# A change to a kernel

A Trainium2 kernel in Tile for eight cores. Each change is traced through the code before it is run; then its result is given, and at the end why.

## The inputs

From the reference program:

~~~python
kernel_name = 'mk_vit_tower_postln_d1_tok_img512_r4_fbab72'
~~~

The reference program's inputs, by name, type and shape, before any split over the cores:

~~~text
x: bfloat16 [64, 84, 84, 3]
L0_tok_conv_w: bfloat16 [16, 16, 15, 128]
L0_tok_conv_b: bfloat16 [128]
L0_tok_gamma: bfloat16 [128]
L0_tok_beta: bfloat16 [128]
L0_tok_dense_w: bfloat16 [128, 128]
L0_tok_dense_b: bfloat16 [128]
L0_attn_K1_w: bfloat16 [128, 128]
L0_attn_K1_b: bfloat16 [128]
L0_attn_Q1_w: bfloat16 [128, 128]
L0_attn_K2_w: bfloat16 [128, 128]
L0_attn_K2_b: bfloat16 [128]
L0_attn_Q2_w: bfloat16 [128, 128]
L0_attn_V_w: bfloat16 [128, 128]
L0_attn_lambda_q1: bfloat16 [8, 1]
L0_attn_lambda_k1: bfloat16 [8, 1]
L0_attn_lambda_q2: bfloat16 [8, 1]
L0_attn_lambda_k2: bfloat16 [8, 1]
L0_attn_gn_w: bfloat16 [128]
L0_attn_gn_b: bfloat16 [128]
L0_attn_out_w: bfloat16 [128, 128]
L0_attn_out_b: bfloat16 [128]
L0_ffn_gfc1_w: bfloat16 [128, 128]
L0_ffn_gfc1_b: bfloat16 [128]
L0_ffn_gfc2_w: bfloat16 [8, 128]
L0_ffn_gfc2_b: bfloat16 [8]
L0_ffn_W1: bfloat16 [512, 128]
L0_ffn_b1: bfloat16 [512]
L0_ffn_W2: bfloat16 [128, 512]
L0_ffn_b2: bfloat16 [128]
L0_ffn_ln_g: bfloat16 [128]
L0_ffn_ln_b: bfloat16 [128]
L0_ffn_tv_W1: bfloat16 [8, 512, 128]
L0_ffn_tv_b1: bfloat16 [8, 512]
L0_ffn_tv_W2: bfloat16 [8, 128, 512]
L0_ffn_tv_b2: bfloat16 [8, 128]
L0_ffn_tv_ln_g: bfloat16 [8, 128]
L0_ffn_tv_ln_b: bfloat16 [8, 128]
~~~

## The kernel

This version passes the check below.

~~~python
import contextlib
import concourse.bass as bass
from concourse import mybir
from concourse.libnrt import PhysicalAddress
from concourse.replica_groups import logical_to_physical_core_id
from concourse.kernels.custom_comms.operand import get_peer_info
BF = mybir.dt.bfloat16
F32 = mybir.dt.float32
ACT = mybir.ActivationFunctionType
ALU = mybir.AluOpType
AX = mybir.AxisListType
def input_shard_spec():
    c8 = ("core_a", "core_b", "hbm")
    return {"x": (c8, None, None, None), "L0_ffn_tv_W1": (c8, None, None), "L0_ffn_tv_W2": (c8, None, None)}
def _t(h):
    return h[tuple(slice(None) for _ in h.shape)]
def _d(h, offset, dims):
    return bass.AP(_t(h).tensor, offset, [list(d) for d in dims])
def kernel(tc, ins, outs):
    nc = tc.nc
    I = lambda n: ins[n]
    out = outs[0]
    with tc.sbuf_pool(name="sb", bufs=1) as sb, tc.psum_pool(name="ps", bufs=1) as ps:
        ncnt = [0]
        def S(shape, dt, name):
            return sb.tile(shape, dt, name=name)
        def PB(bank, shape, dt, name):
            ncnt[0] += 1
            return ps.tile(shape, dt, name=f"{name}_{ncnt[0]}", offset=2048 * bank)
        def after(*ins):
            es = contextlib.ExitStack()
            for i in ins:
                es.enter_context(tc.issue_after(i.ins))
            return es
        nc.scalar.preload_act_table_set("natural_log_exp_and_others")
        xt = S([40, 5 + 18 * 252], BF, "xt")
        onesq = S([128, 512], BF, "onesq")
        nc.vector.memset(onesq[:], 1.0)
        nc.vector.memset(xt[0:8, 0:257], 0.0)
        wc = S([128, 2, 5, 384], BF, "wc")
        nc.sync.dma_start(out=xt[8:40, 2:4541], in_=_d(I("x"), 15 * 252 - 3, [[4032, 4], [21168, 8], [1, 4539]]))
        nc.sync.dma_start(out=xt[0:8, 257:4541], in_=_d(I("x"), 0, [[21168, 8], [1, 4284]]))
        wb = S([96, 5, 384], BF, "wb")
        for h in range(2):
            nc.sync.dma_start(
                out=wc[:, h, :, :],
                in_=_d(I("L0_tok_conv_w"), h * 128 * 1920, [[1920, 128], [1, 1920]]),
            )
        nc.sync.dma_start(out=wb[:], in_=_d(I("L0_tok_conv_w"), 5 * 16 * 1920, [[1920, 96], [1, 1920]]))
        xq = S([40, 2, 18, 54], BF, "xq")
        xqc = S([40, 3 * 972 + 64], BF, "xqc")
        nc.vector.memset(xqc[:, 2916:2980], 0.0)
        wrm = PB(7, [128, 512], F32, "wrm")
        for i in range(8):
            nc.tensor.matmul(wrm[:], onesq[:, 0:128], onesq[:], start=True, stop=True)
        ident = S([128, 128], BF, "ident")
        nc.gpsimd.memset(ident[:], 1.0)
        nc.gpsimd.affine_select(out=ident[:], in_=ident[:], compare_op=ALU.is_equal, fill=0.0, base=0,
                                pattern=[[-1, 128]], channel_multiplier=1)
        PBASE = 56
        pm = S([128, 336], BF, "pm")
        nc.vector.memset(pm[:], 0.0)
        nc.vector.tensor_copy(
            pm[:, PBASE:PBASE + 144].rearrange("p (a b) -> p a b", a=8)[:, :, 0:16],
            ident[:].rearrange("p (a b) -> p a b", a=8),
        )
        zt = S([128, 8, 32], BF, "zt")
        qt = [S([128, 8, 32], BF, f"qt{g}") for g in range(2)]
        vbd = S([128, 8, 2, 4, 16], BF, "vbd")
        at = [S([128, 2, 2, 4, 32], BF, f"at{T}") for T in range(2)]
        nc.vector.memset(zt[:], 0.0)
        for g in range(2):
            nc.vector.memset(qt[g][:], 0.0)
        nc.vector.memset(vbd[:], 0.0)
        for T in range(2):
            nc.vector.memset(at[T][:], 0.0)
        vec = S([8, 128], BF, "vec")
        for i, n in enumerate(["L0_tok_dense_b", "L0_attn_out_b", "L0_tok_conv_b", "L0_tok_gamma", "L0_tok_beta",
                               "L0_attn_gn_w", "L0_attn_gn_b", "L0_ffn_gfc1_b"]):
            nc.gpsimd.dma_start(out=vec[i:i + 1, :], in_=_d(I(n), 0, [[128, 1], [1, 128]]))
        wn = S([128, 8, 128], BF, "wn")
        wnames = ["L0_attn_Q1_w", "L0_attn_Q2_w", "L0_attn_K1_w", "L0_attn_K2_w", "L0_attn_V_w", "L0_attn_out_w", "L0_ffn_gfc1_w"]
        dw = S([128, 128], BF, "dw")
        nc.sync.dma_start(out=dw[:], in_=_t(I("L0_tok_dense_w")))
        for i, n in enumerate(wnames):
            nc.sync.dma_start(out=wn[:, i, :], in_=_t(I(n)))
        nc.sync.dma_start(out=wn[0:8, 7, :], in_=_t(I("L0_ffn_gfc2_w")))
        w1n = S([128, 2, 4, 128], BF, "w1n")
        w2n = S([128, 2, 512], BF, "w2n")
        nc.sync.dma_start(out=w1n[:, 0, :, :], in_=_d(I("L0_ffn_tv_W1"), 0, [[512, 128], [1, 512]]))
        nc.sync.dma_start(out=w2n[:, 0, :], in_=_d(I("L0_ffn_tv_W2"), 0, [[512, 128], [1, 512]]))
        nc.sync.dma_start(out=w1n[:, 1, :, :], in_=_d(I("L0_ffn_W1"), 0, [[512, 128], [1, 512]]))
        nc.sync.dma_start(out=w2n[:, 1, :], in_=_t(I("L0_ffn_W2")))
        cen = S([128, 128], BF, "cen")
        nc.gpsimd.tensor_scalar_add(cen[:], ident[:], -1.0 / 128.0)
        kbrow = S([1, 8, 2, 16], BF, "kbrow")
        for m, n in enumerate(["L0_attn_K1_b", "L0_attn_K2_b"]):
            nc.gpsimd.dma_start(out=kbrow[:, :, m, :], in_=_d(I(n), 0, [[128, 1], [16, 8], [1, 16]]))
        lamr = S([1, 4, 8], BF, "lamr")
        for i, n in enumerate(["L0_attn_lambda_q1", "L0_attn_lambda_q2", "L0_attn_lambda_k1", "L0_attn_lambda_k2"]):
            nc.gpsimd.dma_start(out=lamr[:, i, :], in_=_d(I(n), 0, [[8, 1], [1, 8]]))
        tvb1 = S([8, 512], BF, "tvb1")
        tvb2 = S([9, 128], BF, "tvb2")
        b1r = S([1, 512], BF, "b1r")
        gb2c = S([8, 1], BF, "gb2c")
        gb2r = S([1, 8], BF, "gb2r")
        lnt = S([9, 2, 128], BF, "lnt")
        nc.gpsimd.dma_start(out=gb2r[:], in_=_d(I("L0_ffn_gfc2_b"), 0, [[8, 1], [1, 8]]))
        nc.gpsimd.dma_start(out=gb2c[:], in_=_d(I("L0_ffn_gfc2_b"), 0, [[1, 8], [1, 1]]))
        nc.sync.dma_start(out=tvb1[:], in_=_t(I("L0_ffn_tv_b1")))
        nc.sync.dma_start(out=b1r[:], in_=_d(I("L0_ffn_b1"), 0, [[512, 1], [1, 512]]))
        nc.sync.dma_start(out=tvb2[0:8, :], in_=_t(I("L0_ffn_tv_b2")))
        nc.sync.dma_start(out=tvb2[8:9, :], in_=_d(I("L0_ffn_b2"), 0, [[128, 1], [1, 128]]))
        for i, (a, b) in enumerate([("L0_ffn_tv_ln_g", "L0_ffn_ln_g"), ("L0_ffn_tv_ln_b", "L0_ffn_ln_b")]):
            nc.sync.dma_start(out=lnt[0:8, i, :], in_=_t(I(a)))
            nc.sync.dma_start(out=lnt[8:9, i, :], in_=_d(I(b), 0, [[128, 1], [1, 128]]))
        mrow = S([1, 2, 8, 2, 8], BF, "mrow")
        nc.gpsimd.memset(mrow[:], 0.0)
        mv_ = mrow[:].rearrange("p m a b c -> p m (a b c)").rearrange("p m (a t d) -> p m a t d", a=4, t=2)
        for m in range(2):
            nc.gpsimd.memset(mv_[:, m, :, m, :], 1.0)
        kbd = [S([128, 2, 200], BF, f"kbd{g}") for g in range(2)]
        hones = S([128, 64], BF, "hones")
        nc.gpsimd.memset(hones[:], 0.0)
        for a in range(4):
            nc.gpsimd.memset(hones[32 * a:32 * a + 32, 16 * a:16 * a + 16], 1.0)
        gmat = S([128, 128], F32, "gmat")
        nc.gpsimd.memset(gmat[:], 0.0)
        for g in range(4):
            nc.gpsimd.memset(gmat[32 * g:32 * g + 32, 32 * g:32 * g + 32], 1.0 / 800.0)
        epst = S([128, 2], F32, "epst")
        nc.vector.memset(epst[:, 0:1], 1e-3)
        nc.vector.memset(epst[:, 1:2], 1e-5)
        gx = S([9, 25, 8], BF, "gx")
        nc.gpsimd.memset(gx[:], 1.0)
        coef = S([9, 128], F32, "coef")
        nc.gpsimd.memset(coef[:], 0.03)
        nc.gpsimd.affine_select(out=coef[:], in_=coef[:], compare_op=ALU.is_ge, fill=1.0 - 8 * 0.03, base=7,
                                pattern=[[0, 128]], channel_multiplier=-1)
        lnf = S([9, 2, 128], F32, "lnf")
        nc.gpsimd.tensor_copy(lnf[:], lnt[:])
        onef = S([1, 128], F32, "onef")
        nc.gpsimd.memset(onef[:], 1.0)
        xb = xt[:].ap[0][0]
        for j in range(2):
            nc.vector.tensor_copy(xq[:, j], bass.AP(xt[:].tensor, 2 + 48 * j, [[xb, 40], [252, 18], [1, 54]]))
            if j == 0:
                nc.vector.memset(xq[:, 0, :, 0:3], 0.0)
        for j in (3, 4, 2):
            d_ = xqc[:, (j - 2) * 972:(j - 1) * 972].rearrange("p (c r x) -> p c r x", c=3, r=18)
            s_ = bass.AP(xt[:].tensor, 2 + 48 * j, [[xb, 40], [1, 3], [252, 18], [3, 18]])
            if j == 2:
                nc.vector.tensor_copy(d_, s_)
            else:
                nc.scalar.activation(d_, s_, ACT.Copy)
        R0, GR = [-1, 10, 6], [7, 7, 4]
        xka = S([128, 5, 200], BF, "xka")
        xkb = S([128, 4, 200], BF, "xkb")
        xp = PB(0, [128, 2, 1024], BF, "xp")
        def xtr(j, t):
            g, c = divmod(t, 3)
            r, n = R0[g] + 1, GR[g]
            m = 18 * n
            if j < 2:
                src = bass.AP(xq[:].tensor, j * 972 + r * 54 + c, [[xq[:].ap[0][0], 40], [3, m]])
            else:
                m = 128
                k = (j - 2) * 972 + c * 324 + r * 18
                src = xqc[:, k:k + 128]
            bk, tt = (0, t) if t < 5 else (1, t - 5)
            nc.tensor.transpose(xp[0:m, bk, tt * 200 + j * 40:tt * 200 + j * 40 + 40], src, ident[0:40, 0:40])
        SH = [(0, 0), (0, -1), (0, 1), (-1, 0), (1, 0)]
        fp = [PB(4 + g, [128, 384], F32, "fp") for g in range(3)]
        we = [S([128, 384], BF, f"we{g}") for g in range(3)]
        M = [128, 128, 72]
        P0 = [0, 8, 5]
        WS = [wc[:, 0], wc[:, 1], wb[:]]
        for j in (0, 1, 3, 2, 4):
            for t in range(9):
                xtr(j, t)
        nc.vector.tensor_copy(xka[0:126, 0:5, :], xp[0:126, 0, 0:1000].rearrange("p (t c) -> p t c", t=5))
        nc.scalar.activation(xkb[0:126, 0:1, :], xp[0:126, 1, 0:200].rearrange("p (t c) -> p t c", t=1), ACT.Copy)
        nc.scalar.activation(xkb[0:72, 1:4, :], xp[0:72, 1, 200:800].rearrange("p (t c) -> p t c", t=3), ACT.Copy)
        for g in range(3):
            k = 96 if g == 2 else 128
            for i, (a, b) in enumerate(SH):
                off = PBASE + (R0[g] - P0[g] - a) * 18 - 1 - b
                nc.tensor.matmul(fp[g][0:M[g], :], pm[0:k, off:off + M[g]], WS[g][:, i, :], start=(i == 0), stop=(i == 4))
            if g == 1:
                nc.vector.tensor_copy(we[g][0:M[g]], fp[g][0:M[g]])
            else:
                nc.scalar.activation(we[g][0:M[g]], fp[g][0:M[g]], ACT.Copy)
        cp = PB(3, [128, 512], F32, "cp")
        nc.tensor.matmul(cp[:, 272:280], vec[:], ident[0:8, 0:8], start=True, stop=True)
        cf = S([128, 8], F32, "cf")
        nc.vector.tensor_copy(cf[:], cp[:, 272:280])
        yp = PB(7, [128, 200], F32, "yp")
        for t in range(9):
            g, c = divmod(t, 3)
            K = 18 * GR[g]
            xk = xka[0:K, t, :] if t < 5 else xkb[0:K, t - 5, :]
            nc.tensor.matmul(yp[:], we[g][0:K, c * 128:c * 128 + 128], xk, start=(t == 0), stop=(t == 8))
        yb = S([128, 8, 25], BF, "yb")
        ypv = yp[:].rearrange("p (j i b) -> p b i j", j=5, i=5)
        ybv = yb[:].rearrange("p b (i j) -> p b i j", i=5)
        nc.vector.tensor_scalar_add(ybv, ypv, cf[:, 2:3])
        yc = PB(4, [128, 200], F32, "yc")
        nc.tensor.matmul(yc[:], cen[:], yb[:].rearrange("p b s -> p (b s)"), start=True, stop=True)
        sq = S([128, 200], BF, "sq")
        nc.scalar.activation(sq[:], yc[:], ACT.Square)
        wp = PB(2, [128, 8, 128], BF, "wp")
        for i in range(4):
            nc.tensor.transpose(wp[:, i, :], wn[:, i, :], ident[:])
        dwp = PB(0, [128, 128], BF, "dwp")
        nc.tensor.transpose(dwp[:], dw[:], ident[:])
        wqk = S([128, 2, 8, 2, 16], BF, "wqk")
        for u in range(2):
            nc.vector.tensor_copy(wqk[:, u].rearrange("p h m d -> p m h d"), wp[:, 2 * u:2 * u + 2, :].rearrange("p m (h d) -> p m h d", h=8))
        dwT = S([128, 128], BF, "dwT")
        nc.scalar.activation(dwT[:], dwp[:], ACT.Copy)
        colb = S([128, 8], BF, "colb")
        nc.scalar.activation(colb[:], cp[:, 272:280], ACT.Copy)
        wcp = PB(1, [128, 512], F32, "wcp")
        pe_w = nc.tensor.matmul(wcp[:], dwT[:], wqk[:].rearrange("p u h m d -> p (u h m d)"), start=True, stop=True)
        wcq = S([128, 2, 2, 128], BF, "wcq")
        nc.vector.tensor_scalar_mul(wcq[:, 0].rearrange("p g d -> p (g d)"), wcp[:, 0:256], cf[:, 3:4])
        nc.vector.tensor_scalar_mul(wcq[:, 1].rearrange("p g d -> p (g d)"), wcp[:, 256:512], cf[:, 3:4])
        with after(pe_w):
            vp = PB(5, [128, 200], F32, "vp")
            nc.tensor.matmul(vp[:], onesq[:, 0:128], sq[:], start=True, stop=True)
        rs1 = S([128, 200], F32, "rs1")
        nc.scalar.activation(rs1[:], vp[:], ACT.Ln, bias=epst[:, 0:1], scale=1.0 / 128.0)
        ac_x = nc.scalar.activation(rs1[:], rs1[:], ACT.Exp, scale=-0.5)
        yn = S([128, 200], BF, "yn")
        nc.vector.tensor_mul(yn[:], yc[:], rs1[:])
        wd = S([128, 128], BF, "wd")
        nc.gpsimd.tensor_scalar_mul(wd[:], dw[:], cf[:, 3:4])
        nc.tensor.matmul(cp[:, 290:291], dw[:], colb[:, 4:5], start=True, stop=True)
        zb = S([128, 1], F32, "zb")
        nc.vector.tensor_add(zb[:], cp[:, 290:291], cf[:, 0:1])
        zbb = S([128, 1], BF, "zbb")
        nc.vector.tensor_copy(zbb[:], zb[:])
        w_ = wqk[:].rearrange("p u h m d -> p (u h m d)")
        for g in range(2):
            nc.tensor.matmul(cp[:, 284 + g:285 + g], w_[:, g * 128:g * 128 + 128], zbb[:], start=True, stop=True)
            nc.tensor.matmul(cp[:, 286 + g:287 + g], w_[:, 256 + g * 128:384 + g * 128], zbb[:], start=True, stop=False)
            nc.tensor.matmul(cp[:, 286 + g:287 + g], kbrow[:].rearrange("p h m d -> p (h m d)")[:, g * 128:g * 128 + 128], onesq[0:1, 0:1], start=False, stop=True)
        for m in range(2):
            nc.tensor.matmul(cp[:, 288 + m:289 + m], mrow[:, m].rearrange("p a b c -> p (a b c)"), onesq[0:1, 0:1], start=True, stop=True)
        qkc = S([128, 6], F32, "qkc")
        nc.vector.tensor_copy(qkc[:], cp[:, 284:290])
        kbm = S([128, 2], F32, "kbm")
        nc.vector.tensor_scalar_mul(kbm[:], qkc[:, 4:6], qkc[:, 3:4])
        qk = [PB(6 + g, [128, 2, 200], F32, f"qk{g}") for g in range(2)]
        for g in range(2):
            for u in range(2):
                pe_k = nc.tensor.matmul(qk[g][:, u, :], wcq[:, u, g, :], yn[:], start=True, stop=True)
        dv_k = nc.vector.tensor_scalar_add(qt[0][:, :, 0:25], qk[0][:, 0, :].rearrange("p (b s) -> p b s", b=8), qkc[:, 0:1])
        nc.scalar.activation(qt[1][:, :, 0:25], qk[1][:, 0, :].rearrange("p (b s) -> p b s", b=8), ACT.Identity, bias=qkc[:, 1:2])
        for m in range(2):
            dv_k = nc.vector.tensor_scalar(kbd[0][:, m, :], qk[0][:, 1, :], qkc[:, 2:3], qkc[:, 4 + m:5 + m], op0=ALU.add, op1=ALU.mult)
            ac_q = nc.scalar.activation(kbd[1][:, m, :], qk[1][:, 1, :], ACT.Identity, bias=kbm[:, m:m + 1], scale=qkc[:, 4 + m:5 + m])
        with after(pe_k, ac_q, dv_k):
            zp = PB(0, [128, 200], F32, "zp")
            nc.tensor.matmul(zp[:], wd[:], yn[:], start=True, stop=True)
            nc.vector.tensor_scalar_add(zt[:, :, 0:25], zp[:].rearrange("p (b s) -> p b s", b=8), zb[:, 0:1])
            nc.tensor.transpose(wp[:, 4, :], wn[:, 4, :], ident[:])
            wp2 = PB(0, [128, 3, 128], BF, "wp2")
            for i in range(5, 7):
                nc.tensor.transpose(wp2[:, i - 5, :], wn[:, i, :], ident[:])
            nc.tensor.transpose(wp2[:, 2, 0:8], wn[0:8, 7, :], ident[0:8, 0:8])
            wrest = S([128, 392], BF, "wrest")
            ac_v = nc.scalar.activation(wrest[:, 0:128], wp[:, 4, :], ACT.Copy)
            wv, wo, wg1, wg2 = wrest[:, 0:128], wrest[:, 128:256], wrest[:, 256:384], wrest[:, 384:392]
        sp = PB(4, [128, 4, 512], F32, "sp")
        for T in range(2):
            for i4 in range(4):
                b = T * 4 + i4
                for hg in range(2):
                    for a in range(4):
                        o_ = sp[32 * i4:32 * i4 + 32, a, T * 100 + hg * 50:T * 100 + hg * 50 + 50]
                        pe_s = nc.tensor.matmul(o_, qt[hg][32 * a:32 * a + 32, b, :],
                                         kbd[hg][32 * a:32 * a + 32, :, b * 25:b * 25 + 25],
                                         start=True, stop=True, tile_position=(32 * a, 32 * i4))
        with after(pe_s):
            vps = PB(2, [128, 8, 2, 16], F32, "vps")
            for b in range(8):
                for a in range(4):
                    nc.tensor.matmul(vps[32 * a:32 * a + 32, b], zt[:, b, :],
                                     wv.rearrange("p (g a d) -> p a g d", g=2, a=4)[:, a], start=True, stop=True)
            for a in range(4):
                e = slice(32 * a, 32 * a + 32)
                nc.scalar.activation(vbd[e, :, :, a, :], vps[e], ACT.Copy)
        def smax(T):
            sv = sp[:, :, T * 100:T * 100 + 100].rearrange("p a (g k) -> p a g k", k=25)
            mx = S([128, 4, 4, 1], F32, f"mx{T}")
            nc.vector.tensor_reduce(out=mx[:, :, :, 0], in_=sv, op=ALU.max, axis=AX.X)
            e0 = S([128, 4, 4, 25], F32, f"e0{T}")
            nc.vector.tensor_sub(e0[:], sv, mx[:].to_broadcast([128, 4, 4, 25]))
            return nc.scalar.activation(at[T][:, :, :, :, 0:25].rearrange("p g m a k -> p a (g m) k"), e0[:], ACT.Exp, scale=0.25)
        smax(0)
        ac_e1 = smax(1)
        wown = S([128, 8, 128], BF, "wown")
        wbase = S([128, 8, 128], BF, "wbase")
        wall = S([128, 8, 8, 128], BF, "wall")
        def fw_transpose(u, w, bank):
            tw = PB(bank, [128, 4, 128], F32 if w else BF, "tw")
            for ft in range(4):
                if w == 0:
                    nc.tensor.transpose(tw[:, ft, :], w1n[:, u, ft, :], ident[:])
                else:
                    nc.tensor.matmul(tw[:, ft, :], w2n[:, u, :].rearrange("p (f t) -> p t f", t=4)[:, ft, :], cen[:], start=True, stop=True)
            return tw
        nc.vector.tensor_copy(wown[:, 0:4], fw_transpose(0, 0, 0)[:])
        with after(ac_v):
            nc.scalar.activation(wown[:, 4:8], fw_transpose(0, 1, 1)[:], ACT.Copy)
        with tc.collective(replica_groups=[list(range(8))], shared_outs=[wall[:]], sems=1) as cc:
            (recv,) = cc.sems
            inc = cc.remote_dma_broadcast_einops(wall[:].rearrange("p e w d -> p e (w d)"), wown[:].rearrange("p w d -> p (w d)"),
                                                 remote_sem=recv, repeat="R p f -> S p R f")
            cc.wait_inc(recv, inc, acquire=[wall[:]])
        lmul = S([1, 2, 8], F32, "lmul")
        nc.gpsimd.tensor_mul(lmul[:], lamr[:, 0:2, :], lamr[:, 2:4, :])
        lexp = S([1, 2, 8], F32, "lexp")
        with after(ac_q):
            nc.scalar.activation(lexp[:], lmul[:], ACT.Exp)
        lneg = S([1, 8, 1], F32, "lneg")
        nc.gpsimd.tensor_sub(lneg[:, :, 0], lexp[:, 1, :], lexp[:, 0, :])
        nc.gpsimd.tensor_scalar_add(lneg[:], lneg[:], -0.2)
        l16 = S([1, 8, 16], F32, "l16")
        nc.gpsimd.tensor_copy(l16[:], lneg[:].to_broadcast([1, 8, 16]))
        gb2f = S([8, 1], F32, "gb2f")
        nc.gpsimd.tensor_copy(gb2f[:], gb2c[:])
        tvm = S([9, 2], F32, "tvm")
        tvb2c = S([9, 128], BF, "tvb2c")
        with after(dv_k):
            nc.vector.tensor_reduce(out=tvm[:, 0:1], in_=tvb2[:], op=ALU.add, axis=AX.X)
        nc.gpsimd.tensor_scalar_mul(tvm[:, 1:2], tvm[:, 0:1], 1.0 / 128.0)
        nc.gpsimd.tensor_scalar_sub(tvb2c[:], tvb2[:], tvm[:, 1:2])
        with after(pe_s):
            nc.tensor.matmul(cp[:, 0:128], dwT[:], cen[:], start=True, stop=True)
            nc.tensor.matmul(cp[:, 128:256], wn[:, 5, :], cen[:], start=True, stop=True)
            for ft in range(4):
                nc.tensor.matmul(cp[:, 300 + ft:301 + ft], b1r[:].rearrange("p (f t) -> p t f", t=4)[:, ft, :], onesq[0:1, 0:1], start=True, stop=True)
            nc.tensor.matmul(cp[:, 305:313], onesq[0:1, 0:128], gb2r[:], start=True, stop=True)
            nc.scalar.activation(wrest[:, 128:392], wp2[:].rearrange("p i d -> p (i d)")[:, 0:264], ACT.Copy)
            nc.tensor.matmul(cp[:, 316:317], wo, colb[:, 6:7], start=True, stop=True)
            c1 = S([128, 1], F32, "c1")
            nc.vector.tensor_add(c1[:], cp[:, 316:317], cf[:, 1:2])
            c2 = S([128, 1], BF, "c2")
            nc.vector.tensor_add(c2[:], c1[:], zb[:])
            nc.tensor.matmul(cp[:, 304:305], cen[:], c2[:], start=True, stop=True)
            nc.tensor.matmul(cp[:, 313:314], l16[:].rearrange("p a b -> p (a b)"), onef[:, 0:1], start=True, stop=True)
            lc = S([128, 14], F32, "lc")
            nc.vector.tensor_copy(lc[:], cp[:, 300:314])
        o = S([128, 8, 25], F32, "o")
        st = S([128, 2, 8], F32, "st")
        acs = []
        def attn(T, *prev):
            i_ = slice(4 * T, 4 * T + 4)
            tp = PB(T, [128, 4, 128], BF, f"tp{T}")
            with after(*prev):
                for q in range(4):
                    nc.tensor.transpose(tp[:, q, :], at[T][:].rearrange("p g m a k -> p (g m) (a k)")[:, q, :], ident[:])
            att = S([128, 2, 2, 128], BF, f"att{T}")
            nc.vector.tensor_copy(att[:].rearrange("p g m q -> p (g m q)"), tp[:].rearrange("p m q -> p (m q)"))
            atv = att[:].rearrange("p g m (i q) -> p g m i q", i=4)
            op = PB(2 + T, [128, 2, 2, 4, 32], F32, f"op{T}")
            for hg in range(2):
                h = slice(64 * hg, 64 * hg + 64)
                nc.tensor.matmul(op[h, 1, :, :, 0:25], hones[:], atv[:, hg, :, :, 0:25], start=True, stop=True)
            for hg in range(2):
                h = slice(64 * hg, 64 * hg + 64)
                for i4 in range(4):
                    pe_o = nc.tensor.matmul(op[h, 0, :, i4, 0:25], vbd[:, T * 4 + i4, hg].rearrange("p a d -> p (a d)"),
                                     atv[:, hg, :, i4, 0:25], start=True, stop=True)
            rS = S([128, 2, 4, 25], F32, f"rS{T}")
            nc.scalar.activation(rS[:], op[:, 1, :, :, 0:25], ACT.Ln)
            acs.append(nc.scalar.activation(rS[:], rS[:], ACT.Exp, scale=-1.0))
            ow = S([128, 2, 4, 25], F32, f"ow{T}")
            nc.vector.tensor_mul(ow[:], op[:, 0, :, :, 0:25], rS[:])
            nc.vector.scalar_tensor_tensor(o[:, i_], ow[:, 1], lc[:, 13:14], ow[:, 0], op0=ALU.mult, op1=ALU.add)
            osq = S([128, 4, 25], F32, f"osq{T}")
            nc.scalar.activation(osq[:], o[:, i_], ACT.Square)
            nc.vector.tensor_reduce(out=st[:, 0, i_], in_=o[:, i_], op=ALU.add, axis=AX.X)
            nc.vector.tensor_reduce(out=st[:, 1, i_], in_=osq[:], op=ALU.add, axis=AX.X)
            return pe_o
        attn(0)
        pe_o = attn(1)
        with after(acs[0]):
            wdC = S([128, 128], BF, "wdC")
            nc.scalar.activation(wdC[:], cp[:, 0:128], ACT.Copy, scale=cf[:, 3:4])
            wosC = S([128, 128], BF, "wosC")
            nc.scalar.activation(wosC[:], cp[:, 128:256], ACT.Copy, scale=cf[:, 5:6])
        with after(acs[1], pe_o):
            nc.scalar.activation(wbase[:, 0:4], fw_transpose(1, 0, 1)[:], ACT.Copy)
        with after(pe_o):
            lp = PB(7, [128, 256], F32, "lp")
            nc.tensor.matmul(lp[:], coef[:], lnf[:].rearrange("p a b -> p (a b)"), start=True, stop=True)
            lng = S([128, 2, 128], F32, "lng")
            nc.scalar.activation(lng[:].rearrange("p a b -> p (a b)"), lp[:], ACT.Copy)
        gp = PB(4, [128, 16, 1], F32, "gp")
        pe_gp = nc.tensor.matmul(gp[:, :, 0], gmat[:], st[:].rearrange("p a b -> p (a b)"), start=True, stop=True)
        gv = S([128, 8], F32, "gv")
        nc.scalar.activation(gv[:], gp[:, 0:8, 0], ACT.Square)
        nc.vector.tensor_sub(gv[:], gp[:, 8:16, 0], gv[:])
        grs = S([128, 8, 1], F32, "grs")
        nc.scalar.activation(grs[:, :, 0], gv[:], ACT.Ln, bias=epst[:, 1:2])
        ac_g = nc.scalar.activation(grs[:], grs[:], ACT.Exp, scale=-0.5)
        oc = S([128, 8, 25], F32, "oc")
        nc.vector.tensor_sub(oc[:], o[:], gp[:, 0:8, :].to_broadcast([128, 8, 25]))
        on = S([128, 25, 8], BF, "on")
        nc.vector.tensor_mul(on[:].rearrange("p s b -> p b s"), oc[:], grs[:].to_broadcast([128, 8, 25]))
        hx = S([128, 25, 8], BF, "hx")
        hxf = hx[:].rearrange("p s b -> p (s b)")
        rp = PB(6, [128, 200], F32, "rp")
        nc.tensor.matmul(rp[:], wdC[:], yn[:].rearrange("p (b s) -> p s b", b=8), start=True, stop=False)
        pe_rp = nc.tensor.matmul(rp[:], wosC[:], on[:].rearrange("p s b -> p (s b)"), start=False, stop=True)
        s2 = S([128, 200], BF, "s2")
        nc.scalar.activation(s2[:], rp[:], ACT.Square, bias=lc[:, 4:5])
        v2 = PB(5, [128, 200], F32, "v2")
        pe_v2 = nc.tensor.matmul(v2[:], onesq[:, 0:128], s2[:], start=True, stop=True)
        r2 = S([128, 200], F32, "r2")
        nc.scalar.activation(r2[:], v2[:], ACT.Ln, bias=epst[:, 1:2], scale=1.0 / 128.0)
        nc.scalar.activation(r2[:], r2[:], ACT.Exp, scale=-0.5)
        nc.vector.scalar_tensor_tensor(hxf, rp[:], lc[:, 4:5], r2[:], op0=ALU.add, op1=ALU.mult)
        G = S([128, 8, 8], BF, "G")
        xg = S([128, 8, 25, 8], BF, "xg")
        def gscale(dst, src, e0=0, e1=8):
            n = e1 - e0
            s_ = bass.AP(src.tensor, src.offset, [[src.ap[0][0], 128], [0, n], [8, 25], [1, 8]])
            g_ = bass.AP(G[:].tensor, 8 * e0, [[G[:].ap[0][0], 128], [8, n], [0, 25], [1, 8]])
            return nc.vector.tensor_mul(dst[:, e0:e1], s_, g_)
        gh = PB(7, [128, 200], F32, "gh")
        pe_gh = nc.tensor.matmul(gh[:], wg1, hxf, start=True, stop=True)
        ghr = S([128, 25, 8], F32, "ghr")
        ac_gh = nc.scalar.activation(ghr[:].rearrange("p s b -> p (s b)"), gh[:], ACT.Relu, bias=cf[:, 7:8])
        ghs = S([128, 8], F32, "ghs")
        nc.vector.tensor_reduce(out=ghs[:], in_=ghr[:].rearrange("p s b -> p b s"), op=ALU.add, axis=AX.X)
        pr = S([128, 8, 8], BF, "pr")
        wg2b = bass.AP(wrest[:].tensor, 384, [[wrest[:].ap[0][0], 128], [1, 8], [0, 8]])
        ghsb = bass.AP(ghs[:].tensor, 0, [[ghs[:].ap[0][0], 128], [0, 8], [1, 8]])
        nc.vector.tensor_mul(pr[:], wg2b, ghsb)
        ghb = S([128, 8], BF, "ghb")
        nc.gpsimd.tensor_copy(ghb[:], ghs[:])
        gq = PB(4, [128, 128], F32, "gq")
        pe_gq = nc.tensor.matmul(gq[:, 0:64], onesq[:, 0:128], pr[:].rearrange("p e b -> p (e b)"), start=True, stop=True)
        nc.tensor.matmul(gq[0:8, 64:72], wg2, ghb[:], start=True, stop=True)
        gb = bass.AP(lc[:].tensor, 5, [[lc[:].ap[0][0], 128], [1, 8], [0, 8]])
        nc.vector.scalar_tensor_tensor(G[:], gq[:, 0:64].rearrange("p (e b) -> p e b", e=8), 1.0 / 25.0, gb, op0=ALU.mult, op1=ALU.add)
        for e0, e1 in [(0, 2), (2, 4), (4, 8)]:
            dv_x = gscale(xg[:], hx[:], e0, e1)
        gqb = bass.AP(gq[:].tensor, gq[:].offset + 64, [[gq[:].ap[0][0], 8], [0, 25], [1, 8]])
        nc.scalar.activation(gx[0:8], gqb, ACT.Identity, bias=gb2f[:, 0:1], scale=1.0 / 25.0)
        with after(pe_gh, ac_gh):
            nc.scalar.activation(wbase[:, 4:8], fw_transpose(1, 1, 1)[:], ACT.Copy)
        gxf = gx[:].rearrange("p s b -> p (s b)")
        H = [(0, 128), (128, 200)]
        hl = [S([128, 128], F32, f"hl{u}") for u in range(2)]
        mine = [S([128, 128], BF, "mine0"), S([72, 128], BF, "mine1")]
        hr = S([128, 4, 200], BF, "hr")
        hg_ = [S([128, 8, 25, 8], BF, f"hg{ft}") for ft in range(4)]
        FB = [0, 5, 4, 1]
        def warm(n):
            w = PB(2, [128, 128], F32, "w")
            for _ in range(n):
                nc.tensor.matmul(w[:], onesq[:, 0:128], onesq[:, 0:128], start=True, stop=True)
        with after(pe_gp, ac_g):
            warm(2)
        with after(pe_rp):
            warm(4)
        with after(pe_v2):
            warm(10)
        with after(pe_gh):
            warm(4)
        with after(pe_gq, dv_x):
            hqp = PB(6, [128, 2, 128], F32, "hqp")
            for u in range(2):
                n = H[u][1] - H[u][0]
                nc.tensor.matmul(hqp[0:n, u, :], hxf[:, slice(*H[u])], ident[:], start=True, stop=True)
                nc.vector.tensor_add(hl[u][0:n], hqp[0:n, u, :], lng[0:n, 1, :])
            warm(3)
        def f1(ft):
            fps = PB(FB[ft], [128, 200], F32, f"f1{ft}")
            with after(pe_gq):
                nc.tensor.matmul(fps[:], wbase[:, ft, :], hxf, start=True, stop=False)
            for e in range(8):
                nc.tensor.matmul(fps[:], wall[:, e, ft, :], xg[:, e].rearrange("p s b -> p (s b)"), start=False, stop=False)
            nc.tensor.matmul(fps[:], tvb1[:].rearrange("p (f t) -> p t f", t=4)[:, ft, :], gxf[0:8], start=False, stop=True)
            nc.scalar.activation(hr[:, ft, :], fps[:], ACT.Relu, bias=lc[:, ft:ft + 1])
            src = hr[:, ft, :]
            gscale(hg_[ft][:], src)
        fo = [PB(2 + u, [H[u][1] - H[u][0], 128], F32, f"fo{u}") for u in range(2)]
        def f2(u, ft):
            h = slice(*H[u])
            if ft == 0:
                with after(pe_gq):
                    nc.tensor.matmul(fo[u][:], hxf[:, h], cen[:], start=True, stop=False)
                nc.tensor.matmul(fo[u][:], gxf[:, h], tvb2c[:], start=False, stop=False)
            nc.tensor.matmul(fo[u][:], hr[:, ft, h], wbase[:, 4 + ft, :], start=False, stop=False)
            for e in range(8):
                nc.tensor.matmul(fo[u][:], hg_[ft][:, e].rearrange("p s b -> p (s b)")[:, h], wall[:, e, 4 + ft, :],
                                 start=False, stop=(ft == 3 and e == 7))
        for ft in range(4):
            f1(ft)
        for u in range(2):
            for ft in range(4):
                f2(u, ft)
        def rstd(varap, name):
            r = S([varap.shape[0], 1], F32, name)
            nc.scalar.activation(r[:], varap, ACT.Ln, bias=epst[0:varap.shape[0], 1:2])
            nc.scalar.activation(r[:], r[:], ACT.Exp, scale=-0.5)
            return r
        def stats(src, n, name):
            s6 = S([n, 6], F32, name + "s")
            nc.vector.bn_stats(s6[:], src)
            mv = S([n, 2], F32, name + "m")
            nc.vector.bn_aggr(mv[:], s6[:])
            return mv
        def ln34(u):
            n = H[u][1] - H[u][0]
            s3 = S([n, 128], F32, f"s3{u}")
            r = S([n, 1], F32, f"r3{u}")
            nc.scalar.activation(s3[:], fo[u][:], ACT.Square, accum_out=r[:])
            nc.scalar.activation(r[:], r[:], ACT.Ln, bias=epst[0:n, 1:2], scale=1.0 / 128.0)
            nc.scalar.activation(r[:], r[:], ACT.Exp, scale=-0.5)
            t1 = S([n, 128], F32, f"t1{u}")
            nc.vector.tensor_mul(t1[:], fo[u][:], lng[0:n, 0, :])
            t2 = S([n, 128], F32, f"t2{u}")
            nc.vector.scalar_tensor_tensor(t2[:], t1[:], r[:, 0:1], hl[u][0:n], op0=ALU.mult, op1=ALU.add)
            mv = stats(t2[:], n, f"l4{u}")
            r = rstd(mv[:, 1:2], f"r4{u}")
            nc.vector.tensor_scalar(mine[u][:], t2[:], mv[:, 0:1], r[:, 0:1], op0=ALU.subtract, op1=ALU.mult)
        for u in range(2):
            ln34(u)
        land = tc.dram_tile([1600, 128], BF, name="land")
        ld = land[:]
        zz = S([128, 1600], BF, "zz")
        nc.gpsimd.memset(zz[:], 0.0)
        nc.sync.dma_start(out=bass.AP(ld.tensor, ld.offset, [[1600, 128], [1, 1600]]), in_=zz[:])
        SP_ = [(0, 16), (16, 9)]
        half = [bass.AP(ld.tensor, ld.offset + s0 * 128, [[3200, 64], [1, n * 128]]) for s0, n in SP_]
        with tc.collective(replica_groups=[list(range(8))], shared_outs=[ld], sems=2) as cc:
            for arm in tc.SwitchCoreId([mybir.EngineType.Pool], n=256):
                rank = arm.logical % 8
                base = arm.logical - rank
                addr = [PhysicalAddress.from_phys(logical_to_physical_core_id(base + r, arm.node_id_4), arm.node_id_4) for r in range(8)]
                to = get_peer_info(arm.pa, addr[0])
                for u, (s0, n) in enumerate(SP_):
                    dst = bass.AP(ld.tensor, ld.offset + rank * 25600 + s0 * 128, [[128, n], [3200, 8], [1, 128]])
                    cc.remote_dma(dst, mine[u][:], remote_sem=cc.sems[u], pid=to.peer_pid,
                                  routing_id=to.peer_routing_id, dma_engine_mask=to.peer_dma_mask)
                if rank == 0:
                    inc = sum(get_peer_info(p, addr[0]).peer_dma_mask.bit_count() for p in addr)
                    for u in range(2):
                        cc.wait_inc(cc.sems[u], inc, acquire=[half[u]])
        for u, (s0, n) in enumerate(SP_):
            (nc.sync if u == 0 else nc.scalar).dma_start(out=_d(out, s0 * 128, [[3200, 64], [1, n * 128]]), in_=half[u])
~~~

## The check

Each version is built for the chip and then run in the instruction-level simulator with its race detector on. The run must end, and the outputs must be finite and agree with the reference within bounds. A version can fail by a data race, a semaphore race, a deadlock, NaN or inf, wrong values, a read of memory that it has not written, or a refusal by the build. The simulator fills memory that was never written with NaN and refuses most reads of bytes that still belong to an earlier tile. Tile gives a tile its slot at its first write; tiles of one tag take their slots in the order in which the code first writes them, while other ready work may be reordered; a deadlock over slots is found when the kernel is built.

## Change 1, to the kernel above

~~~diff
--- before.py
+++ after.py
@@ -124,10 +124,10 @@
         nc.gpsimd.memset(hones[:], 0.0)
         for a in range(4):
             nc.gpsimd.memset(hones[32 * a:32 * a + 32, 16 * a:16 * a + 16], 1.0)
-        gmat = S([128, 128], F32, "gmat")
+        gmat = S([128, 128], BF, "gmat")
         nc.gpsimd.memset(gmat[:], 0.0)
         for g in range(4):
-            nc.gpsimd.memset(gmat[32 * g:32 * g + 32, 32 * g:32 * g + 32], 1.0 / 800.0)
+            nc.gpsimd.memset(gmat[32 * g:32 * g + 32, 32 * g:32 * g + 32], 1.0)
         epst = S([128, 2], F32, "epst")
         nc.vector.memset(epst[:, 0:1], 1e-3)
         nc.vector.memset(epst[:, 1:2], 1e-5)
@@ -251,24 +251,34 @@
         nc.vector.tensor_copy(qkc[:], cp[:, 284:290])
         kbm = S([128, 2], F32, "kbm")
         nc.vector.tensor_scalar_mul(kbm[:], qkc[:, 4:6], qkc[:, 3:4])
+        wown = S([128, 8, 128], BF, "wown")
+        wbase = S([128, 8, 128], BF, "wbase")
+        wall = S([128, 8, 8, 128], BF, "wall")
+        def fw_transpose(u, w, bank):
+            tw = PB(bank, [128, 4, 128], F32 if w else BF, "tw")
+            for ft in range(4):
+                if w == 0:
+                    nc.tensor.transpose(tw[:, ft, :], w1n[:, u, ft, :], ident[:])
+                else:
+                    nc.tensor.matmul(tw[:, ft, :], w2n[:, u, :].rearrange("p (f t) -> p t f", t=4)[:, ft, :], cen[:], start=True, stop=True)
+            return tw
+        nc.vector.tensor_copy(wown[:, 0:4], fw_transpose(0, 0, 0)[:])
         qk = [PB(6 + g, [128, 2, 200], F32, f"qk{g}") for g in range(2)]
         for g in range(2):
             for u in range(2):
                 pe_k = nc.tensor.matmul(qk[g][:, u, :], wcq[:, u, g, :], yn[:], start=True, stop=True)
-        dv_k = nc.vector.tensor_scalar_add(qt[0][:, :, 0:25], qk[0][:, 0, :].rearrange("p (b s) -> p b s", b=8), qkc[:, 0:1])
+        nc.vector.tensor_scalar_add(qt[0][:, :, 0:25], qk[0][:, 0, :].rearrange("p (b s) -> p b s", b=8), qkc[:, 0:1])
+        dv_k = nc.vector.scalar_tensor_tensor(
+            kbd[0][:], bass.AP(qk[0][:].tensor, qk[0][:].offset + 200, [[qk[0][:].ap[0][0], 128], [0, 2], [1, 200]]), qkc[:, 2:3],
+            bass.AP(qkc[:].tensor, 4, [[qkc[:].ap[0][0], 128], [1, 2], [0, 200]]), op0=ALU.add, op1=ALU.mult)
         nc.scalar.activation(qt[1][:, :, 0:25], qk[1][:, 0, :].rearrange("p (b s) -> p b s", b=8), ACT.Identity, bias=qkc[:, 1:2])
         for m in range(2):
-            dv_k = nc.vector.tensor_scalar(kbd[0][:, m, :], qk[0][:, 1, :], qkc[:, 2:3], qkc[:, 4 + m:5 + m], op0=ALU.add, op1=ALU.mult)
             ac_q = nc.scalar.activation(kbd[1][:, m, :], qk[1][:, 1, :], ACT.Identity, bias=kbm[:, m:m + 1], scale=qkc[:, 4 + m:5 + m])
         with after(pe_k, ac_q, dv_k):
             zp = PB(0, [128, 200], F32, "zp")
             nc.tensor.matmul(zp[:], wd[:], yn[:], start=True, stop=True)
             nc.vector.tensor_scalar_add(zt[:, :, 0:25], zp[:].rearrange("p (b s) -> p b s", b=8), zb[:, 0:1])
             nc.tensor.transpose(wp[:, 4, :], wn[:, 4, :], ident[:])
-            wp2 = PB(0, [128, 3, 128], BF, "wp2")
-            for i in range(5, 7):
-                nc.tensor.transpose(wp2[:, i - 5, :], wn[:, i, :], ident[:])
-            nc.tensor.transpose(wp2[:, 2, 0:8], wn[0:8, 7, :], ident[0:8, 0:8])
             wrest = S([128, 392], BF, "wrest")
             ac_v = nc.scalar.activation(wrest[:, 0:128], wp[:, 4, :], ACT.Copy)
             wv, wo, wg1, wg2 = wrest[:, 0:128], wrest[:, 128:256], wrest[:, 256:384], wrest[:, 384:392]
@@ -288,30 +298,33 @@
                 for a in range(4):
                     nc.tensor.matmul(vps[32 * a:32 * a + 32, b], zt[:, b, :],
                                      wv.rearrange("p (g a d) -> p a g d", g=2, a=4)[:, a], start=True, stop=True)
-            for a in range(4):
+            def vb_copy(a):
                 e = slice(32 * a, 32 * a + 32)
                 nc.scalar.activation(vbd[e, :, :, a, :], vps[e], ACT.Copy)
+            for a in range(3):
+                vb_copy(a)
+        with after(pe_s):
+            wp2 = PB(0, [128, 3, 128], BF, "wp2")
+            for i in range(5, 7):
+                nc.tensor.transpose(wp2[:, i - 5, :], wn[:, i, :], ident[:])
+            nc.tensor.transpose(wp2[:, 2, 0:8], wn[0:8, 7, :], ident[0:8, 0:8])
+            nc.scalar.activation(wrest[:, 128:392], wp2[:].rearrange("p i d -> p (i d)")[:, 0:264], ACT.Copy)
+            nc.tensor.matmul(cp[:, 316:317], wo, colb[:, 6:7], start=True, stop=True)
+        c2 = S([128, 1], BF, "c2")
         def smax(T):
             sv = sp[:, :, T * 100:T * 100 + 100].rearrange("p a (g k) -> p a g k", k=25)
             mx = S([128, 4, 4, 1], F32, f"mx{T}")
             nc.vector.tensor_reduce(out=mx[:, :, :, 0], in_=sv, op=ALU.max, axis=AX.X)
             e0 = S([128, 4, 4, 25], F32, f"e0{T}")
+            if T == 1:
+                nc.vector.scalar_tensor_tensor(c2[:], cp[:, 316:317], cf[:, 1:2], zb[:], op0=ALU.add, op1=ALU.add)
+                nc.tensor.matmul(cp[:, 304:305], cen[:], c2[:], start=True, stop=True)
             nc.vector.tensor_sub(e0[:], sv, mx[:].to_broadcast([128, 4, 4, 25]))
             return nc.scalar.activation(at[T][:, :, :, :, 0:25].rearrange("p g m a k -> p a (g m) k"), e0[:], ACT.Exp, scale=0.25)
-        smax(0)
+        ac_e0 = smax(0)
         ac_e1 = smax(1)
-        wown = S([128, 8, 128], BF, "wown")
-        wbase = S([128, 8, 128], BF, "wbase")
-        wall = S([128, 8, 8, 128], BF, "wall")
-        def fw_transpose(u, w, bank):
-            tw = PB(bank, [128, 4, 128], F32 if w else BF, "tw")
-            for ft in range(4):
-                if w == 0:
-                    nc.tensor.transpose(tw[:, ft, :], w1n[:, u, ft, :], ident[:])
-                else:
-                    nc.tensor.matmul(tw[:, ft, :], w2n[:, u, :].rearrange("p (f t) -> p t f", t=4)[:, ft, :], cen[:], start=True, stop=True)
-            return tw
-        nc.vector.tensor_copy(wown[:, 0:4], fw_transpose(0, 0, 0)[:])
+        with after(ac_e0):
+            vb_copy(3)
         with after(ac_v):
             nc.scalar.activation(wown[:, 4:8], fw_transpose(0, 1, 1)[:], ACT.Copy)
         with tc.collective(replica_groups=[list(range(8))], shared_outs=[wall[:]], sems=1) as cc:
@@ -343,32 +356,25 @@
             for ft in range(4):
                 nc.tensor.matmul(cp[:, 300 + ft:301 + ft], b1r[:].rearrange("p (f t) -> p t f", t=4)[:, ft, :], onesq[0:1, 0:1], start=True, stop=True)
             nc.tensor.matmul(cp[:, 305:313], onesq[0:1, 0:128], gb2r[:], start=True, stop=True)
-            nc.scalar.activation(wrest[:, 128:392], wp2[:].rearrange("p i d -> p (i d)")[:, 0:264], ACT.Copy)
-            nc.tensor.matmul(cp[:, 316:317], wo, colb[:, 6:7], start=True, stop=True)
-            c1 = S([128, 1], F32, "c1")
-            nc.vector.tensor_add(c1[:], cp[:, 316:317], cf[:, 1:2])
-            c2 = S([128, 1], BF, "c2")
-            nc.vector.tensor_add(c2[:], c1[:], zb[:])
-            nc.tensor.matmul(cp[:, 304:305], cen[:], c2[:], start=True, stop=True)
-            nc.tensor.matmul(cp[:, 313:314], l16[:].rearrange("p a b -> p (a b)"), onef[:, 0:1], start=True, stop=True)
             lc = S([128, 14], F32, "lc")
             nc.vector.tensor_copy(lc[:], cp[:, 300:314])
         o = S([128, 8, 25], F32, "o")
-        st = S([128, 2, 8], F32, "st")
-        acs = []
-        def attn(T, *prev):
+        st = S([128, 2, 8], BF, "st")
+        acs, acq = [], []
+        att = [S([128, 2, 2, 128], BF, f"att{T}") for T in range(2)]
+        for T in range(2):
+            tp = PB(T, [128, 4, 128], BF, f"tp{T}")
+            for q in range(4):
+                pe_t = nc.tensor.transpose(tp[:, q, :], at[T][:].rearrange("p g m a k -> p (g m) (a k)")[:, q, :], ident[:])
+            nc.vector.tensor_copy(att[T][:].rearrange("p g m q -> p (g m q)"), tp[:].rearrange("p m q -> p (m q)"))
+        def attn(T):
             i_ = slice(4 * T, 4 * T + 4)
-            tp = PB(T, [128, 4, 128], BF, f"tp{T}")
-            with after(*prev):
-                for q in range(4):
-                    nc.tensor.transpose(tp[:, q, :], at[T][:].rearrange("p g m a k -> p (g m) (a k)")[:, q, :], ident[:])
-            att = S([128, 2, 2, 128], BF, f"att{T}")
-            nc.vector.tensor_copy(att[:].rearrange("p g m q -> p (g m q)"), tp[:].rearrange("p m q -> p (m q)"))
-            atv = att[:].rearrange("p g m (i q) -> p g m i q", i=4)
-            op = PB(2 + T, [128, 2, 2, 4, 32], F32, f"op{T}")
+            atv = att[T][:].rearrange("p g m (i q) -> p g m i q", i=4)
+            op = PB([2, 5][T], [128, 2, 2, 4, 32], F32, f"op{T}")
             for hg in range(2):
                 h = slice(64 * hg, 64 * hg + 64)
-                nc.tensor.matmul(op[h, 1, :, :, 0:25], hones[:], atv[:, hg, :, :, 0:25], start=True, stop=True)
+                with after(pe_t):
+                    nc.tensor.matmul(op[h, 1, :, :, 0:25], hones[:], atv[:, hg, :, :, 0:25], start=True, stop=True)
             for hg in range(2):
                 h = slice(64 * hg, 64 * hg + 64)
                 for i4 in range(4):
@@ -381,9 +387,11 @@
             nc.vector.tensor_mul(ow[:], op[:, 0, :, :, 0:25], rS[:])
             nc.vector.scalar_tensor_tensor(o[:, i_], ow[:, 1], lc[:, 13:14], ow[:, 0], op0=ALU.mult, op1=ALU.add)
             osq = S([128, 4, 25], F32, f"osq{T}")
-            nc.scalar.activation(osq[:], o[:, i_], ACT.Square)
-            nc.vector.tensor_reduce(out=st[:, 0, i_], in_=o[:, i_], op=ALU.add, axis=AX.X)
-            nc.vector.tensor_reduce(out=st[:, 1, i_], in_=osq[:], op=ALU.add, axis=AX.X)
+            acq.append(nc.scalar.activation(osq[:], o[:, i_], ACT.Square))
+            with nc.allow_low_precision("matmul operand"):
+                nc.vector.tensor_reduce(out=st[:, 0, i_], in_=o[:, i_], op=ALU.add, axis=AX.X)
+            with nc.allow_low_precision("matmul operand"):
+                nc.vector.tensor_reduce(out=st[:, 1, i_], in_=osq[:], op=ALU.add, axis=AX.X)
             return pe_o
         attn(0)
         pe_o = attn(1)
@@ -392,9 +400,9 @@
             nc.scalar.activation(wdC[:], cp[:, 0:128], ACT.Copy, scale=cf[:, 3:4])
             wosC = S([128, 128], BF, "wosC")
             nc.scalar.activation(wosC[:], cp[:, 128:256], ACT.Copy, scale=cf[:, 5:6])
-        with after(acs[1], pe_o):
+        with after(acq[1], pe_o):
             nc.scalar.activation(wbase[:, 0:4], fw_transpose(1, 0, 1)[:], ACT.Copy)
-        with after(pe_o):
+        with after(acq[1], pe_o):
             lp = PB(7, [128, 256], F32, "lp")
             nc.tensor.matmul(lp[:], coef[:], lnf[:].rearrange("p a b -> p (a b)"), start=True, stop=True)
             lng = S([128, 2, 128], F32, "lng")
@@ -402,13 +410,13 @@
         gp = PB(4, [128, 16, 1], F32, "gp")
         pe_gp = nc.tensor.matmul(gp[:, :, 0], gmat[:], st[:].rearrange("p a b -> p (a b)"), start=True, stop=True)
         gv = S([128, 8], F32, "gv")
-        nc.scalar.activation(gv[:], gp[:, 0:8, 0], ACT.Square)
-        nc.vector.tensor_sub(gv[:], gp[:, 8:16, 0], gv[:])
+        nc.scalar.activation(gv[:], gp[:, 0:8, 0], ACT.Square, scale=1.0 / 800.0)
+        nc.vector.scalar_tensor_tensor(gv[:], gp[:, 8:16, 0], 1.0 / 800.0, gv[:], op0=ALU.mult, op1=ALU.subtract)
         grs = S([128, 8, 1], F32, "grs")
         nc.scalar.activation(grs[:, :, 0], gv[:], ACT.Ln, bias=epst[:, 1:2])
         ac_g = nc.scalar.activation(grs[:], grs[:], ACT.Exp, scale=-0.5)
         oc = S([128, 8, 25], F32, "oc")
-        nc.vector.tensor_sub(oc[:], o[:], gp[:, 0:8, :].to_broadcast([128, 8, 25]))
+        nc.vector.scalar_tensor_tensor(oc[:], gp[:, 0:8, :].to_broadcast([128, 8, 25]), -1.0 / 800.0, o[:], op0=ALU.mult, op1=ALU.add)
         on = S([128, 25, 8], BF, "on")
         nc.vector.tensor_mul(on[:].rearrange("p s b -> p b s"), oc[:], grs[:].to_broadcast([128, 8, 25]))
         hx = S([128, 25, 8], BF, "hx")
@@ -465,21 +473,15 @@
             w = PB(2, [128, 128], F32, "w")
             for _ in range(n):
                 nc.tensor.matmul(w[:], onesq[:, 0:128], onesq[:, 0:128], start=True, stop=True)
-        with after(pe_gp, ac_g):
-            warm(2)
-        with after(pe_rp):
-            warm(4)
-        with after(pe_v2):
-            warm(10)
-        with after(pe_gh):
-            warm(4)
+        for p, n in [(pe_o, 4), (pe_gp, 10), (pe_rp, 5), (pe_v2, 13), (pe_gh, 7)]:
+            with after(p):
+                warm(n)
         with after(pe_gq, dv_x):
             hqp = PB(6, [128, 2, 128], F32, "hqp")
             for u in range(2):
                 n = H[u][1] - H[u][0]
                 nc.tensor.matmul(hqp[0:n, u, :], hxf[:, slice(*H[u])], ident[:], start=True, stop=True)
                 nc.vector.tensor_add(hl[u][0:n], hqp[0:n, u, :], lng[0:n, 1, :])
-            warm(3)
         def f1(ft):
             fps = PB(FB[ft], [128, 200], F32, f"f1{ft}")
             with after(pe_gq):
~~~

### Trace

**Step 1. The hunks in order.**
- Hunk 1: `gmat` goes from F32 to BF, and its blocks from 1/800 to 1.0.
- Hunk 2: `wown`, `wbase`, `wall` and `fw_transpose` move up, with `fw_transpose(0, 0, 0)` in bank 0. The two `kbd[0]` writes become one `scalar_tensor_tensor` over broadcast views of `qk[0]` and `qkc`. `wp2` leaves its place after `zp`.
- Hunk 3: `vb_copy(3)` is split off. `wp2` (bank 0), the `wrest[:, 128:392]` copy and the `cp[:, 316:317]` matmul move in after `pe_s`. `c2` and the `cp[:, 304:305]` matmul move into `smax(1)`.
- Hunk 4: the block before `lc` loses six instructions. `st` becomes BF, `att` and `tp` move out of `attn`, and `op1` moves from bank 3 to bank 5.
- Hunk 5: `acq` is collected, and the reductions into BF `st` stand under `allow_low_precision`.
- Hunk 6: the `after` anchors of `wbase` and `lp` become `acq[1], pe_o`.
- Hunk 7: the 1/800 moves into the `gv` and `oc` instructions.
- Hunk 8: the warm-up counts change, and all of them use bank 2.

**Step 2. `gmat` and its scale.** The product was (1/800)·sum, and now `gp` holds plain sums. `gv` is Square(`gp`/800), then `gp[8:16]`/800 minus that. `oc` is `gp`·(−1/800) + `o`, which is `o` minus the mean. The algebra agrees with the old form. Both matmul operands are BF now, so the types match. The value 1.0 is exact in bf16, while the rounding of `st` costs about 2^-9 relative, which is small.

**Step 3. The `kbd[0]` instruction.** The `qk[0]` view starts at element 200 with dims [0,2],[1,200], which is `qk[0][:, 1, :]` twice. The `qkc` view starts at 4 with [1,2],[0,200], which gives `qkc[:, 4+m]`. The result is (k + `qkc[2]`)·`qkc[4+m]`, as before. Does it take two PSUM tensor inputs, which the Trainium skill's PSUM page says return zeros for the second? No: `qkc` is an SBUF tile, so only one input is PSUM. `c2` in `smax(1)` reads `cp` in PSUM and `zb` in SBUF, and `oc` reads `gp` and `o`. Each has one PSUM input.

**Step 4. Bank 0.** The order of first writes is `xp`, `dwp`, the new `tw`, `zp`, `wp2`, `tp0`, `fps0`. `tw` is read by the copy into `wown[:, 0:4]`, and its inputs `w1n` and `ident` come early. `zp` is read by the `zt` addition, which feeds the `vps` matmuls. `wp2` is read by the `wrest` copy, which needs only `wp2`. `tp0` follows. Each reader rests on work earlier in the code, so no cycle shows here. The copy reads flat columns 0 to 263, and the transposes write 0–127, 128–255 and 256–263, so it is covered.

**Step 5. Banks 1, 2, 3 and 5.** Bank 1 goes `wcp`, `tw`, `tp1`, and `tw` is drained under `after(ac_v)`. Bank 2 goes `wp`, `vps`, `op0`, warm tiles, `fo0`. `vps` is released only after `vb_copy(3)`, which sits behind `ac_e0`. That instruction needs `sp` and the e0 subtraction of trip T=0, neither of which needs `op0`. `op1` in bank 5 must follow the release of `sp` (banks 4–7), whose last reads are in `smax(1)`. `att[1]` needs the exp of `smax(1)` anyway. `cp` now keeps bank 3 until `fo1`, and its late readers are `wdC` and `wosC`, which depend on `acs[0]`. No cycle appears.

**Step 6. `c2` inside `smax(1)`.** Vector reads `cp[:, 316:317]`, written by the matmul of `wo` and `colb[:, 6:7]`, with `wo` written by the moved copy. That matmul stands before `smax` in the code, under `after(pe_s)`. `c2` equals `cp` + `cf[1]` + `zb`, the old `c1` and `c2` combined. The matmul into column 304 follows it. Both writers exist before their readers.

**Step 7. The removed block before `lc`, statement by statement.** Six things left:
- the `wrest` copy, which reappears in hunk 3;
- the 316 matmul, which reappears in hunk 3;
- `c1`, which is folded into `c2`;
- `c2`, which reappears in `smax(1)`;
- the 304 matmul, which reappears in `smax(1)`;
- `nc.tensor.matmul(cp[:, 313:314], l16[:].rearrange("p a b -> p (a b)"), onef[:, 0:1], ...)`.

Does the last one reappear? The added lines write `cp` at 316:317 and 304:305 only. The unchanged text between hunks 3 and 4 builds `l16` by `nc.gpsimd.tensor_copy(l16[:], ...)` and contains no matmul. `l16` therefore has no reader left.

**Step 8. Who writes column 313?** All writes to `cp` are listed here: 272:280 (`vec`), 290 (`dw`), 284–287, 288–289, 0:128, 128:256, 300–303 (`b1r`), 305:313 (`gb2r`, columns 305 to 312), 316 and 304. Column 313 is in none of them. Bank 3 has no tile before `cp`: `xp` covers 0–1, `fp` 4–6, `wrm` and `yp` 7, `wp` 2, `yc` 4, `vp` 5. So the four bytes at column 313 hold no earlier kernel data either.

**Step 9. Who reads it?** `nc.vector.tensor_copy(lc[:], cp[:, 300:314])` reads columns 300 to 313, on all 128 partitions. Column 313 becomes `lc[:, 13]`. Then `nc.vector.scalar_tensor_tensor(o[:, i_], ow[:, 1], lc[:, 13:14], ow[:, 0], ...)` multiplies the second attention map by it. This holds on every core and every schedule. In the simulator the unwritten bytes are NaN. If the copy let them through, `o`, `st`, `gp` and the output would all be NaN.

**Step 10. The remaining places.** `acs[0]` still exists for `wdC`. `pe_t` is bound after the loop, so it is the last `tp1` transpose. The warm tiles in bank 2 are written only and have no reader. Column 304 is written before `lc` in the code. The anchors for `lp` and `wbase` name instructions already issued. None of these adds a second fault.

**Step 11. Weighing.** The one certain fault is the dropped lambda matmul. The `lc` copy reads a PSUM column that no instruction writes, on every schedule, ahead of any output comparison. The class is a read of never-written memory. NaN spreading to the output is the alternative face of the same fault if the read itself is not stopped. The forecast is a failure at the `lc` copy.

Verdict before the run: it reads memory that it has not written, or goes out of bounds (chance of passing: 2 in 100).

### Result

The version read memory that it had not written, or went out of bounds.

~~~text
concourse.bass_interp.WorkerFailure: Worker process crashed during simulation: 1 (exit code 1), 2 (exit code 1), 3 (exit code 1), 4 (exit code 1), 5 (exit code 1), 6 (exit code 1), 7 (exit code 1), 8 (exit code 1)
Worker 1 raised RuntimeError: Attempt to read data for psum tensor cp_6_307 (id: 6) accessed memory that's partially uninitialized
(The other workers' errors are in this exception's `raised`, and on stderr.)
~~~

## Trying a fix

Steps 7 to 9 found this fault: the dropped matmul of l16 and onef was the only writer of cp column 313. The message's psum tensor cp_6_307 is the tile cp, and "partially uninitialized" fits the lc copy of cp[:, 300:314], where 13 of 14 columns have a writer.

~~~diff
--- before.py
+++ after.py
@@ -357,4 +357,5 @@
                 nc.tensor.matmul(cp[:, 300 + ft:301 + ft], b1r[:].rearrange("p (f t) -> p t f", t=4)[:, ft, :], onesq[0:1, 0:1], start=True, stop=True)
             nc.tensor.matmul(cp[:, 305:313], onesq[0:1, 0:128], gb2r[:], start=True, stop=True)
+            nc.tensor.matmul(cp[:, 313:314], l16[:].rearrange("p a b -> p (a b)"), onef[:, 0:1], start=True, stop=True)
             lc = S([128, 14], F32, "lc")
             nc.vector.tensor_copy(lc[:], cp[:, 300:314])
~~~

With the matmul back, columns 300 to 313 of cp all have a writer before the lc copy, and lc[:, 13:14] is again the negated lambda of each head. It takes no new space, since l16, onef and cp exist. The remaining risk is a second fault hidden behind the stop: an ordering edge of the moved attention transposes or warm tiles that closes a cycle, or bf16 rounding of st. The former would probably have shown at the build. Chance of passing: 88 in 100.

The patched version passed the check.

The run confirms that the restored matmul is enough for the check; the patched version was not run on a chip. The patch cures the fault: `lc[:, 13:14]` holds the lambda factor again. It undoes one deletion of the change, the one at fault, and keeps every other part. The bf16 `st` and the moved tiles passed together with it, and no run tested them alone. The printed code shows no other place to mend.

## Why change 1 failed

The simulator refuses a read that includes unwritten PSUM bytes, and the message reports such a refusal on `cp`. Before the change, the matmul from `l16` filled the last column ahead of the wide copy.

A chip would be harmed too. By the Trainium skill's PSUM page, data and bits persist from whatever ran before on that core, so `lc[:, 13]` would take a leftover value, or 0.0 in a fresh process, and `o` would be wrong with no error.

The trace in hindsight. The forecast was right. Step 7 decided it by accounting for each removed statement, and steps 8 and 9 paired the missing writer with its reader.

Step 7 is false where it says that the unchanged text between hunks 3 and 4 contains no matmul: the matmuls into `cp[:, 0:128]` and `cp[:, 128:256]` stand there. Neither reads `l16` or writes column 313, so the conclusion holds, and step 8, whose list of the writes to `cp` recounts as complete, includes both. Step 5's list for bank 1 is incomplete: `xp` comes before `wcp`, and the two `tw` tiles of `wbase` and the `f1(3)` tile come after `tp1`.

The result settles the doubt left open in steps 9 and 11: the read itself is stopped before any NaN can spread. The absence of cycles claimed in steps 4 and 5 is borne out by the patched version, which differs from the failing one only by the added matmul.

To carry over. When a block that fills parts of one tile is split and moved, match every removed write either to its new place or to the removal of its readers. Then recount the written parts against each remaining read, here the columns of `cp[:, 300:314]`.
